# A change to a kernel

A Trainium2 kernel in Tile for eight cores. Each change is traced through the code before it is run; then its result is given, and at the end why.

## The inputs

From the reference program:

~~~python
kernel_name = 'mk_xattn_ffn_d1_seqx_r8_72e220'
~~~

The reference program's inputs, by name, type and shape, before any split over the cores:

~~~text
x: bfloat16 [64, 64, 128]
ctx_1024: bfloat16 [64, 64, 128]
mask_BxS2_ff1: bfloat16 [64, 64]
L0_xattn_wq: bfloat16 [128, 128]
L0_xattn_wk: bfloat16 [128, 128]
L0_xattn_wv: bfloat16 [128, 128]
L0_xattn_ln_gamma: bfloat16 [128]
L0_xattn_ln_beta: bfloat16 [128]
L0_xattn_dense_w: bfloat16 [128, 128]
L0_xattn_dense_b: bfloat16 [128]
L0_ffn_ln1_g: bfloat16 [128]
L0_ffn_ln1_b: bfloat16 [128]
L0_ffn_ln2_g: bfloat16 [128]
L0_ffn_ln2_b: bfloat16 [128]
L0_ffn_Wq: bfloat16 [128, 128]
L0_ffn_bq: bfloat16 [128]
L0_ffn_Wk: bfloat16 [128, 128]
L0_ffn_bk: bfloat16 [128]
L0_ffn_Wv: bfloat16 [128, 128]
L0_ffn_bv: bfloat16 [128]
L0_ffn_Wp: bfloat16 [128, 128]
L0_ffn_bp: bfloat16 [128]
L0_ffn_gate_W: bfloat16 [128, 8]
L0_ffn_gate_b: bfloat16 [8]
L0_ffn_exp_W1: bfloat16 [8, 128, 512]
L0_ffn_exp_b1: bfloat16 [8, 512]
L0_ffn_exp_W2: bfloat16 [8, 512, 128]
L0_ffn_exp_b2: bfloat16 [8, 128]
~~~

## The kernel

This version passes the check below.

~~~python
import concourse.tile as tile
from concourse import bass, mybir
from concourse.libnrt import PhysicalAddress, get_dma_mask_from_physical, logical_to_physical_core_id
from contextlib import ExitStack
BF = mybir.dt.bfloat16
HF = mybir.dt.float16
F32 = mybir.dt.float32
OP = mybir.AluOpType
AF = mybir.ActivationFunctionType
AX = mybir.AxisListType
def input_shard_spec():
    r = ("core_a", "core_b", "hbm")
    return {
        "x": (r, None, None),
        "ctx_1024": (r, None, None),
        "mask_BxS2_ff1": (r, None),
    }
def kernel(tc, ins, outs):
    nc = tc.nc
    V, A, G, S, T = nc.vector, nc.scalar, nc.gpsimd, nc.sync, nc.tensor
    out = outs[0]
    QS = 8 ** -0.5
    with ExitStack() as es:
        cp = es.enter_context(tc.sbuf_pool(name="const", bufs=1))
        wp = es.enter_context(tc.sbuf_pool(name="work", bufs=2))
        pp = es.enter_context(tc.psum_pool(name="ps", bufs=2))
        def const(shape, dt, name):
            return cp.tile(shape, dt, name=name)
        def work(shape, dt, name, bufs=4):
            return wp.tile(shape, dt, name=name, tag=name, bufs=bufs)
        GR = [(0, 2), (2, 2)]
        RB = [4, 3]
        OG = [(0, 2), (2, 1), (3, 1)]
        def ring(g):
            r = g % len(RB)
            return pp.tile([128, 512], F32, name=f"h{r}", tag=f"h{r}", bufs=RB[r])
        def rtr(g, dt=HF):
            return ring(g)[:].bitcast(dt)[:, 0:512]
        def aux():
            return pp.tile([128, 512], F32, name="aux", tag="aux", bufs=1)
        def flat(ap):
            return ap.rearrange("p a b -> p (a b)")
        def order(first, second):
            tc.add_manual_dep(second.ins, first.ins.name,
                              mybir.DependencyInfo(mybir.DependencyClass.NoSync, mybir.DependencyReason.DATA),
                              reason="activation tables")
        seg = {"tab": None, "ins": []}
        def act(*a, **k):
            i = A.activation(*a, **k)
            if seg["tab"] is not None:
                order(seg["tab"], i)
            seg["ins"].append(i)
            return i
        def table(name):
            t = A.preload_act_table_set(name)
            for x in seg["ins"]:
                order(x, t)
            seg["tab"], seg["ins"] = t, []
        es.enter_context(nc.allow_low_precision(reason="exact small integers"))
        x_sb = const([128, 4, 128], BF, "x_sb")
        c_sb = const([128, 4, 128], BF, "c_sb")
        wqkv = const([128, 3, 128], BF, "wqkv")
        dw = const([128, 128], BF, "dw")
        rowsA = const([8, 128], BF, "rowsA")
        g_rep = const([128, 128], BF, "g_rep")
        b_rep = const([128, 128], BF, "b_rep")
        S.dma_start(out=c_sb[:], in_=ins["ctx_1024"][:, :, :].rearrange("(c b) s d -> (b s) c d", b=2))
        S.dma_start(out=x_sb[:], in_=ins["x"][:, :, :].rearrange("(c b) s d -> (b s) c d", b=2))
        for i, n in ((0, "wq"), (1, "wk"), (2, "wv")):
            A.dma_start(out=wqkv[:, i, :], in_=ins["L0_xattn_" + n][:, :])
        S.dma_start(out=g_rep[:], in_=ins["L0_xattn_ln_gamma"][:].partition_broadcast(128))
        S.dma_start(out=b_rep[:], in_=ins["L0_xattn_ln_beta"][:].partition_broadcast(128))
        V.memset(rowsA[:], 0.0)
        S.dma_start(out=rowsA[0:1, :], in_=ins["L0_xattn_ln_beta"][:].unsqueeze(0))
        S.dma_start(out=rowsA[1:2, :], in_=ins["L0_xattn_dense_b"][:].unsqueeze(0))
        S.dma_start(out=rowsA[2:6, :], in_=ins["mask_BxS2_ff1"][:, :].rearrange("(c b) s -> c (b s)", b=2))
        A.dma_start(out=dw[:], in_=ins["L0_xattn_dense_w"][:, :])
        table("natural_log_exp_and_others")
        rowsB = const([8, 128], BF, "rowsB")
        for i, n in enumerate(["ln1_g", "ln1_b", "ln2_g", "ln2_b", "bq", "bk", "bv"]):
            S.dma_start(out=rowsB[i:i + 1, :], in_=ins["L0_ffn_" + n][:].unsqueeze(0))
        wB = const([128, 4, 128], BF, "wB")
        for i, n in enumerate(["Wq", "Wk", "Wv", "Wp"]):
            S.dma_start(out=wB[:, i, :], in_=ins["L0_ffn_" + n][:, :])
        bp = const([128, 128], BF, "bp")
        S.dma_start(out=bp[:], in_=ins["L0_ffn_bp"][:].partition_broadcast(128))
        b1r = const([32, 128], BF, "b1r")
        S.dma_start(out=b1r[:], in_=ins["L0_ffn_exp_b1"][:, :].rearrange("e (c p) -> (e c) p", p=128))
        gw = const([128, 8], BF, "gw")
        S.dma_start(out=gw[:], in_=ins["L0_ffn_gate_W"][:, :])
        gb = const([128, 8], BF, "gb")
        S.dma_start(out=gb[:], in_=ins["L0_ffn_gate_b"][:].partition_broadcast(128))
        eb2 = const([8, 128], BF, "eb2")
        S.dma_start(out=eb2[:], in_=ins["L0_ffn_exp_b2"][:, :])
        W1 = const([128, 8, 512], BF, "W1")
        W2 = const([128, 8, 4, 128], BF, "W2")
        for e in range(0, 8, 2):
            S.dma_start(out=W1[:, e:e + 2, :], in_=ins["L0_ffn_exp_W1"][e:e + 2, :, :].rearrange("e d h -> d e h"))
            S.dma_start(out=W2[:, e:e + 2, :, :], in_=ins["L0_ffn_exp_W2"][e:e + 2, :, :].rearrange("e (c p) d -> p e c d", p=128))
        on128 = const([128, 128], BF, "on128")
        V.memset(on128[:], 1.0 / 128)
        wz = const([128, 512], BF, "wz")
        V.memset(wz[:], 1.0)
        def warm(ps, n):
            for _ in range(n):
                T.matmul(ps[:, 0:512], on128[:], wz[:], start=True, stop=True, skip_group_check=True)
        ident = const([128, 128], BF, "ident")
        V.memset(ident[:], 0.0)
        G.affine_select(out=ident[:], in_=ident[:], compare_op=OP.not_equal, fill=1.0, base=0,
                        pattern=[[-1, 128]], channel_multiplier=1)
        idh = const([128, 128], HF, "idh")
        V.tensor_copy(idh[:], ident[:])
        CC = const([128, 2, 128], HF, "CC")
        V.tensor_scalar(CC[:, 0, :], ident[:], -1.0 / 128, None, op0=OP.add)
        V.tensor_tensor(CC[:, 1, :], CC[:, 0, :], g_rep[:], op=OP.mult)
        F = const([128, 4, 136], BF, "F")
        V.memset(F[:], 0.0)
        for b in range(2):
            sl = slice(64 * b, 64 * b + 64)
            G.affine_select(out=F[sl], in_=F[sl], compare_op=OP.not_equal, fill=1.0, base=8,
                            pattern=[[-128, 4], [-1, 136]], channel_multiplier=8)
        one1 = const([128, 128], BF, "one1")
        G.tensor_copy(one1[:], ident[:, 0:1].to_broadcast([128, 128]))
        def cbias(v, name):
            t = const([128, 1], F32, name)
            V.memset(t[:], v)
            return t
        e6 = cbias(1e-6, "e6")
        e5 = cbias(1e-5, "e5")
        e10 = cbias(1e-10, "e10")
        e11 = cbias(1e-11, "e11")
        mhalf = const([128, 2], F32, "mhalf")
        V.memset(mhalf[:], -0.5)
        vbdAf = [const([128, 288], HF, f"vbdA{c}") for c in range(4)]
        vabf = [const([128, 288], HF, f"vab{c}") for c in range(4)]
        vbdA = [t[:].rearrange("p (a b c) -> p a b c", a=2, b=16) for t in vbdAf]
        vab = [t[:].rearrange("p (a b c) -> p a b c", a=2, b=16) for t in vabf]
        for c in range(4):
            G.memset(vbdAf[c][:].bitcast(F32), 0.0)
            G.memset(vabf[c][:].bitcast(F32), 0.0)
        xT = const([128, 4, 128], BF, "xT")
        cT = const([128, 4, 128], BF, "cT")
        ps = aux()
        warm(ps, 6)
        ps = rtr(1, BF)
        for c in range(4):
            T.transpose(ps[:, c * 128:(c + 1) * 128], c_sb[:, c, :], ident[:])
        V.tensor_copy(flat(cT[:]), ps[:])
        ps = rtr(1, BF)
        for c in range(4):
            T.transpose(ps[:, c * 128:(c + 1) * 128], x_sb[:, c, :], ident[:])
        V.tensor_copy(flat(xT[:]), ps[:])
        T4 = const([128, 4, 128], HF, "T4")
        ps = ring(0)
        for i in (1, 2, 0):
            T.matmul(ps[:, i * 128:(i + 1) * 128], wqkv[:, i, :], CC[:, 0, :] if i == 0 else ident[:],
                     start=True, stop=True, skip_group_check=True)
        A.copy(flat(T4[:, 0:3, :]), ps[:, 0:384])
        wc = const([128, 4, 2, 128], HF, "wc")
        wcf = wc[:].rearrange("p w a b -> p (w a b)")
        pskv = ring(0)
        for i in (1, 2):
            T.matmul(pskv[:, (i - 1) * 256:i * 256], T4[:, i, :], flat(CC[:]), start=True, stop=True, skip_group_check=True)
        V.tensor_copy(wcf[:, 256:768], pskv[:])
        psq = ring(0)
        T.matmul(psq[:, 0:256], T4[:, 0, :], flat(CC[:]), start=True, stop=True, skip_group_check=True)
        A.copy(wcf[:, 0:256], psq[:, 0:256])
        px = ring(0)
        T.matmul(px[:], CC[:, 0, :], flat(xT[:]), start=True, stop=True)
        sqx = const([128, 512], BF, "sqx")
        A.activation(sqx[:], px[:], AF.Square, scale=1e-3)
        def prepD():
            ps = aux()
            T.matmul(ps[:, 0:128], dw[:], ident[:], start=True, stop=True)
            V.tensor_copy(T4[:, 3, :], ps[:, 0:128])
            ps = aux()
            T.matmul(ps[:, 0:256], T4[:, 3, :], flat(CC[:]), start=True, stop=True)
            A.copy(wcf[:, 768:1024], ps[:, 0:256])
            ps = aux()
            T.matmul(ps[0:1, 0:256], dbh[:], flat(CC[:]), start=True, stop=True)
            V.tensor_copy(dbr[0:1, :], ps[0:1, 0:256])
        ps = rtr(1, BF)
        T.transpose(ps[:, 0:8], rowsA[:], ident[0:8, 0:8])
        colA = const([128, 8], F32, "colA")
        V.tensor_copy(colA[:], ps[:, 0:8])
        betae = const([128, 1], F32, "betae")
        V.tensor_scalar(betae[:], colA[:, 0:1], 1e-6, None, op0=OP.add)
        dbh = const([128, 1], HF, "dbh")
        V.tensor_copy(dbh[:], ps[:, 1:2])
        em = colA[:, 2:6]
        em2 = const([128, 4], F32, "em2")
        V.tensor_mul(em2[:], em, em)
        dbr = const([128, 256], HF, "dbr")
        G.memset(dbr[:], 0.0)
        for c in range(4):
            for b in range(2):
                sl = slice(64 * b, 64 * b + 64)
                G.tensor_copy(vbdA[c][sl, b, :, 8:9], em[sl, c:c + 1].unsqueeze(2).to_broadcast([64, 16, 1]))
                V.tensor_scalar(vab[c][sl, b, :, 0:8], b_rep[sl, :].rearrange("p (h e) -> p h e", e=8), em2[sl, c:c + 1], None, op0=OP.mult)
        xb = const([128, 4, 128], F32, "xb")
        G.tensor_tensor(xb[:], x_sb[:], b_rep[:].unsqueeze(1).to_broadcast([128, 4, 128]), op=OP.add)
        bd = const([128, 16], BF, "bd")
        V.tensor_reduce(bd[:], ident[:].rearrange("p (h e) -> p h e", e=8), axis=AX.X, op=OP.add)
        mk1 = const([128, 64], BF, "mk1")
        G.memset(mk1[:], 0.0)
        for b in range(2):
            sl = slice(64 * b, 64 * b + 64)
            G.affine_select(out=mk1[sl], in_=mk1[sl], compare_op=OP.is_ge, fill=-1e30, base=0,
                            pattern=[[-1, 64]], channel_multiplier=1)
        RF = [const([128, 4, 64], BF, f"RF{c}") for c in range(4)]
        for c in range(4):
            G.memset(flat(RF[c][:]).bitcast(F32), 0.0)
        G.affine_select(out=RF[0][64:128], in_=RF[0][64:128], compare_op=OP.is_ge, fill=-1e30, base=0,
                        pattern=[[0, 4], [1, 64]], channel_multiplier=-1)
        for c in range(1, 4):
            G.tensor_copy(RF[c][64:128], RF[0][64:128])
        I2 = const([128, 64], BF, "I2")
        V.tensor_tensor(I2[:], ident[:, 0:64], ident[:, 64:128], op=OP.add)
        li = const([32, 4, 2], BF, "li")
        V.tensor_reduce(li[:], ident[0:32, 0:32].rearrange("p (b j i) -> p i b j", b=2, j=4), axis=AX.X, op=OP.add)
        jm = const([32, 4], BF, "jm")
        V.tensor_reduce(jm[:], ident[0:32, 0:32].rearrange("p (b j i) -> p j b i", b=2, j=4), axis=AX.XY, op=OP.add)
        mi = const([128, 4], F32, "mi")
        V.tensor_reduce(mi[:], ident[:].rearrange("p (j i e) -> p i j e", j=4, i=4), axis=AX.XY, op=OP.add)
        L = const([128, 4, 2, 64], BF, "L")
        G.memset(L[:].rearrange("p a b c -> p (a b c)").bitcast(F32), 0.0)
        G.tensor_copy(L[0:32], li[:].unsqueeze(3).to_broadcast([32, 4, 2, 64]))
        G.tensor_copy(L[64:128], ident[64:128, 64:128].unsqueeze(1).unsqueeze(1).to_broadcast([64, 4, 2, 64]))
        bm = const([128, 2], BF, "bm")
        V.memset(bm[:], 0.0)
        V.memset(bm[0:64, 0:1], 1.0)
        V.memset(bm[64:128, 1:2], 1.0)
        Qm = const([128, 4, 512], HF, "Qm")
        G.memset(flat(Qm[:]).bitcast(F32), 0.0)
        Ki = const([128, 4, 512], HF, "Ki")
        vbdBf = [const([128, 288], HF, f"vbdB{c}") for c in range(4)]
        vbdB = [t[:].rearrange("p (a b c) -> p a b c", a=16, b=2) for t in vbdBf]
        for c in range(4):
            G.memset(vbdBf[c][:].bitcast(F32), 0.0)
            G.memset(vbdB[c][0:64, :, 0, 8:9], 1.0)
            G.memset(vbdB[c][64:128, :, 1, 8:9], 1.0)
        att = const([128, 4, 16, 8], HF, "att")
        aT = const([128, 8, 16, 4], HF, "aT")
        x1a = const([128, 4, 128], F32, "x1a")
        h0 = const([128, 4, 128], F32, "h0")
        n1T = const([128, 4, 128], HF, "n1T")
        x2 = const([128, 4, 128], F32, "x2")
        n2T = const([128, 4, 128], HF, "n2T")
        acc = const([128, 4, 128], F32, "acc")
        wf = const([128, 4, 8], F32, "wf")
        NG = len(GR)
        osb = [const([128, n, 128], BF, f"osb{g}") for g, (c0, n) in enumerate(OG)]
        every = [const([128, 8, n * 128], BF, f"every{g}") for g, (c0, n) in enumerate(OG)]
        for g in range(len(OG)):
            G.memset(flat(every[g][:]).bitcast(F32), 0.0)
        colB = const([128, 8], F32, "colB")
        bqs = const([128, 1], F32, "bqs")
        b1c = const([128, 32], F32, "b1c")
        def prepB():
            ps = aux()[:].bitcast(BF)
            T.transpose(ps[:, 0:7], rowsB[0:7, :], ident[0:7, 0:7])
            V.tensor_copy(colB[:, 0:7], ps[:, 0:7])
            G.tensor_scalar(bqs[:], colB[:, 4:5], QS, None, op0=OP.mult)
            ps = aux()[:].bitcast(BF)
            T.transpose(ps[:, 0:32], b1r[:], ident[0:32, 0:32])
            V.tensor_copy(b1c[:], ps[:, 0:32])
        qT = const([128, 512], HF, "qT")
        qn = const([128, 512], HF, "qn")
        def tok(g):
            c0, n = GR[g]
            return slice(128 * c0, 128 * (c0 + n)), 128 * n
        def phaseQ(g):
            sl, N = tok(g)
            xh = flat(xT[:])[:, sl]
            pq = ring(g)
            T.matmul(pq[:, 0:N], wc[:, 0, 0, :], xh, start=True, stop=True, skip_group_check=True)
            sq = work([128, N], BF, f"sq{N}")
            A.activation(sq[:], pq[:, 0:N], AF.Square)
            if N == 128:
                pqg = pq[:, 256:384]
            else:
                pqg = ring(g)[:, 0:N]
            T.matmul(pqg, wc[:, 0, 1, :], xh, start=True, stop=True, skip_group_check=True)
            T.matmul(pq[:, N:2 * N], on128[:], sqx[:, sl], start=True, stop=False, skip_group_check=True)
            T.matmul(pq[:, N:2 * N], on128[:], sq[:], start=False, stop=True, skip_group_check=True)
            rq = work([128, N], F32, f"rq{N}")
            act(rq[:], pq[:, N:2 * N], AF.Ln, bias=e11[:])
            act(rq[:], rq[:], AF.Exp, scale=-0.5)
            V.tensor_tensor(qn[:, sl], pqg, rq[:], op=OP.mult)
            V.tensor_scalar(qT[:, sl], qn[:, sl], betae[:], 1e-6, op0=OP.add, op1=OP.max)
        SA = [None] * NG
        def phaseA0(g):
            c0, n = GR[g]
            ss = work([128, n, 2], F32, f"ss{n}")
            rs = work([128, n, 2], F32, f"rs{n}")
            rv = work([128, n], F32, f"rv{n}")
            pk_ = []
            for k in range(n):
                ps = ring(g)
                pk_.append(ps)
                T.matmul(ps[:, 0:512], cT[:, c0 + k, :], wcf[:, 256:768], start=True, stop=True)
                junk = work([128, 128], BF, "junk")
                A.activation(junk[:], ps[:, 0:128], AF.Square, accum_out=ss[:, k, 0:1])
                A.activation(junk[:], ps[:, 256:384], AF.Square, accum_out=ss[:, k, 1:2])
            act(rs[:], ss[:], AF.Ln, scale=1.0 / 128, bias=e6[:])
            act(rs[:], rs[:], AF.Exp, scale=-0.5)
            V.tensor_tensor(rv[:], rs[:, :, 1], em2[:, c0:c0 + n], op=OP.mult)
            SA[g] = (rs, rv, pk_)
        def phaseA1(g):
            c0, n = GR[g]
            rs, rv, pk_ = SA[g]
            for k in range(n):
                c = c0 + k
                ps = pk_[k]
                kp = work([128, 128], HF, "kp")
                V.scalar_tensor_tensor(kp[:], ps[:, 128:256], rs[:, k, 0:1], b_rep[:], op0=OP.mult, op1=OP.add)
                V.tensor_scalar(kp[:], kp[:], 0.0, 1e-6, op0=OP.max, op1=OP.add)
                va = vbdA[c]
                for b in range(2):
                    sl = slice(64 * b, 64 * b + 64)
                    A.activation(va[sl, b, :, 0:8], ps[sl, 384:512].rearrange("p (h e) -> p h e", e=8), AF.Copy, scale=rv[sl, k:k + 1])
                pk = ring(g)
                T.matmul(pk[:, 0:288], kp[:], vabf[c][:], start=True, stop=False)
                T.matmul(pk[:, 0:288], kp[:], vbdAf[c][:], start=False, stop=True)
                kvb = work([128, 2, 16, 9], HF, "kvb")
                V.tensor_tensor(kvb[:], pk[:, 0:288].rearrange("p (a h e) -> p a h e", a=2, h=16),
                                bd[:].unsqueeze(1).unsqueeze(3).to_broadcast([128, 2, 16, 9]), op=OP.mult)
                kvf = kvb[:].rearrange("p b h e -> p b (h e)")
                pn = ring(g)
                for b in range(2):
                    T.matmul(pn[64 * b:64 * b + 64, 0:144], qT[:, 128 * c + 64 * b:128 * c + 64 * b + 64], kvf[:, b, :],
                             start=True, stop=True, skip_group_check=True)
                pnv = pn[:, 0:144].rearrange("p (h e) -> p h e", h=16)
                z = work([128, 16], F32, "z")
                V.tensor_scalar(z[:], pnv[:, :, 8], 1e-6, None, op0=OP.add)
                V.reciprocal(z[:], z[:])
                V.tensor_tensor(att[:, c, :, :], pnv[:, :, 0:8],
                                z[:].unsqueeze(2).to_broadcast([128, 16, 8]), op=OP.mult)
        def phaseA2(g):
            c0, n = GR[g]
            w = 16 * n
            pa = [ring(g), ring(g)]
            for m in range(4):
                for e in range(8):
                    for b in range(2):
                        sl = slice(64 * b, 64 * b + 64)
                        T.matmul(pa[b][:, m * w:(m + 1) * w], F[sl, m, 8 - e:136 - e], att[sl, c0:c0 + n, :, e],
                                 start=(e == 0), stop=(e == 7), skip_group_check=True)
            for b in range(2):
                dst = aT[:].rearrange("p (c b) h n -> p c b h n", b=2)[:, c0:c0 + n, b]
                src = pa[b][:, 0:4 * w].rearrange("p (n b h) -> p b h n", n=4, b=n)
                if b:
                    V.tensor_copy(dst, src)
                else:
                    A.copy(dst, src)
        def phaseA3(g):
            c0, n = GR[g]
            s2 = work([128, n], F32, f"s2{n}")
            pd = ring(g)
            for k in range(n):
                c = c0 + k
                o = 256 * k
                T.matmul(pd[:, o:o + 256], one1[:], dbr[:], start=True, stop=False, skip_group_check=True)
                T.matmul(pd[:, o:o + 256], aT[:, 2 * c:2 * c + 2, :, :].rearrange("p b h n -> p (b h n)"),
                         wcf[:, 768:1024], start=False, stop=True, skip_group_check=True)
            for k in range(n):
                junk = work([128, 128], BF, "junk")
                A.activation(junk[:], pd[:, 256 * k:256 * k + 128], AF.Square, accum_out=s2[:, k:k + 1])
            r2 = work([128, n], F32, f"r2{n}")
            act(r2[:], s2[:], AF.Ln, scale=1.0 / 128, bias=e6[:])
            act(r2[:], r2[:], AF.Exp, scale=-0.5)
            for k in range(n):
                c = c0 + k
                V.scalar_tensor_tensor(x1a[:, c, :], pd[:, 256 * k + 128:256 * k + 256], r2[:, k:k + 1], xb[:, c, :], op0=OP.mult, op1=OP.add)
        def stats(src, g, name):
            c0, n = GR[g]
            mv = work([128, n, 2], F32, f"mv{name}{n}")
            for k in range(n):
                st = work([128, 6], F32, "st" + name)
                V.bn_stats(st[:], src[:, c0 + k, :])
                V.bn_aggr(mv[:, k, :], st[:])
            return mv
        def phaseB0(g):
            c0, n = GR[g]
            sl, N = tok(g)
            mv = stats(x1a, g, "b")
            rr = work([128, 2, n], F32, f"rrb{n}")
            act(rr[:, 0, :], mv[:, :, 1], AF.Ln, scale=1.0 + 1e-5, bias=e10[:])
            act(rr[:, 1, :], mv[:, :, 1], AF.Ln, bias=e5[:])
            act(rr[:], rr[:], AF.Exp, scale=-0.5)
            n1 = work([128, n, 128], HF, f"n1{n}", bufs=2)
            pt = rtr(g)
            for k in range(n):
                c = c0 + k
                V.tensor_scalar(n1[:, k, :], x1a[:, c, :], mv[:, k, 0:1], rr[:, 0, k:k + 1], op0=OP.subtract, op1=OP.mult)
                G.tensor_scalar(h0[:, c, :], x1a[:, c, :], mv[:, k, 0:1], rr[:, 1, k:k + 1], op0=OP.subtract, op1=OP.mult)
                G.tensor_tensor(h0[:, c, :], h0[:, c, :], bp[:], op=OP.add)
                T.transpose(pt[:, 128 * k:128 * k + 128], n1[:, k, :], idh[:])
            A.activation(flat(n1T[:])[:, sl], pt[:, 0:N], AF.Identity, scale=colB[:, 0:1], bias=colB[:, 1:2])
        def phaseB1(g):
            c0, n = GR[g]
            sl, N = tok(g)
            n1h = flat(n1T[:])[:, sl]
            pq = ring(g)
            T.matmul(pq[:, N:2 * N], wB[:, 1, :], n1h, start=True, stop=True, skip_group_check=True)
            T.matmul(pq[:, 0:N], wB[:, 0, :], n1h, start=True, stop=True, skip_group_check=True)
            kT = work([128, N], HF, f"kT{N}", bufs=2)
            V.tensor_scalar(kT[:], pq[:, N:2 * N], colB[:, 5:6], None, op0=OP.add)
            for i in range(4):
                V.tensor_scalar(Ki[:, i, sl], kT[:], mi[:, i:i + 1], None, op0=OP.mult)
            for j in range(4):
                ps_ = slice(32 * j, 32 * j + 32)
                A.activation(Qm[ps_, j, sl], pq[ps_, 0:N], AF.Identity, scale=QS, bias=bqs[ps_, :])
            if n == 1:
                pv = pq[:, 256:384]
            else:
                pv = ring(g)[:, 0:N]
            for k in range(n):
                T.matmul(pv[:, 128 * k:128 * k + 128], n1T[:, c0 + k, :], wB[:, 2, :], start=True, stop=True, skip_group_check=True)
            for k in range(n):
                vb = vbdB[c0 + k]
                for b in range(2):
                    rs_ = slice(64 * b, 64 * b + 64)
                    A.copy(vb[rs_, :, b, 0:8], pv[rs_, 128 * k:128 * k + 128].rearrange("p (h e) -> p h e", h=16))
        Pt = [None] * 4
        nbs = [None] * 4
        gof = [g for g, (c0, n) in enumerate(GR) for _ in range(n)]
        def phaseSa(c):
            nm = work([128, 16], BF, "nm")
            for hh in range(2):
                s1 = ring(gof[c])
                for jj in range(2):
                    for b in range(2):
                        t0 = c * 128 + 64 * b
                        T.matmul(s1[64 * b:64 * b + 64, jj * 256:jj * 256 + 256],
                                 Qm[:, 2 * hh + jj, t0:t0 + 64], Ki[:, :, t0:t0 + 64], start=(jj == 0), stop=False, skip_group_check=True)
                for b in range(2):
                    T.matmul(s1[64 * b:64 * b + 64, :], ident[:, 64 * b:64 * b + 64], mk1[:].unsqueeze(1).to_broadcast([128, 8, 64]),
                             start=False, stop=True, skip_group_check=True)
                V.tensor_reduce(nm[:, 8 * hh:8 * hh + 8], s1[:].rearrange("p (h k) -> p h k", h=8), axis=AX.X, op=OP.max, negate=True)
            nb = work([128, 2, 16], BF, "nb")
            V.tensor_tensor(nb[:], nm[:].unsqueeze(1).to_broadcast([128, 2, 16]), bm[:].unsqueeze(2).to_broadcast([128, 2, 16]), op=OP.mult)
            nbs[c] = (nb, s1)
        def phaseSb(c):
            nb, pr = nbs[c]
            T.matmul(pr[0:32, 0:64], flat(nb[:]), I2[:], start=True, stop=True, skip_group_check=True)
            R = RF[c]
            V.tensor_tensor(R[0:32], pr[0:32, 0:64].unsqueeze(1).to_broadcast([32, 4, 64]),
                            jm[:].unsqueeze(2).to_broadcast([32, 4, 64]), op=OP.mult)
            P = work([128, 4, 4, 64], HF, "P", bufs=4)
            s2s = []
            for ii in range(2):
                s2 = ring(gof[c])
                s2s.append(s2)
                for i2 in range(2):
                    for b in range(2):
                        t0 = c * 128 + 64 * b
                        T.matmul(s2[64 * b:64 * b + 64, i2 * 256:i2 * 256 + 256],
                                 Ki[:, 2 * ii + i2, t0:t0 + 64], Qm[:, :, t0:t0 + 64], start=(i2 == 0), stop=False, skip_group_check=True)
            for ii in range(2):
                for i2 in range(2):
                    for b in range(2):
                        T.matmul(s2s[ii][64 * b:64 * b + 64, i2 * 256:(i2 + 1) * 256], L[:, 2 * ii + i2, b, :], flat(R[:]),
                                 start=False, stop=True, skip_group_check=True)
                act(P[:, 2 * ii:2 * ii + 2, :, :].rearrange("p a b c -> p (a b c)"), s2s[ii][:], AF.Exp)
            Pt[c] = P
        def phasePV(c):
            P, vb = Pt[c], vbdB[c]
            g = gof[c]
            po = ring(g)
            for h in range(16):
                j, i = h // 4, h % 4
                T.matmul(po[0:64, h * 18:(h + 1) * 18], P[:, i, j, :], vb[:, h, :, :].rearrange("p a b -> p (a b)"),
                         start=True, stop=True, skip_group_check=True)
            pov = po[0:64, 0:288].rearrange("p (h b e) -> p h b e", h=16, b=2)
            rz = work([64, 2, 16], F32, "rz")
            V.reciprocal(rz[:], pov[:, :, :, 8].rearrange("p h b -> p b h"))
            y = work([64, 2, 16, 8], HF, "y")
            V.tensor_tensor(y[:], pov[:, :, :, 0:8].rearrange("p h b e -> p b h e"), rz[:].unsqueeze(3).to_broadcast([64, 2, 16, 8]), op=OP.mult)
            pt = rtr(g)
            for b in range(2):
                T.transpose(pt[:, 64 * b:64 * b + 64], y[:, b, :, :].rearrange("p h e -> p (h e)"), idh[0:64, 0:64])
            yT = work([128, 128], HF, "yT")
            A.activation(yT[:], pt[:, 0:128], AF.Identity, bias=colB[:, 6:7])
            pp_ = ring(g)
            T.matmul(pp_[:, 0:128], yT[:], wB[:, 3, :], start=True, stop=True)
            V.tensor_tensor(x2[:, c, :], pp_[:, 0:128], h0[:, c, :], op=OP.add)
        S12 = [None] * NG
        def phaseCa(g):
            c0, n = GR[g]
            sl, N = tok(g)
            mv = stats(x2, g, "c")
            ve = work([128, n], F32, f"vec{n}")
            G.tensor_scalar(ve[:], mv[:, :, 1], 1e-5, None, op0=OP.add)
            rr = work([128, n], F32, f"rrc{n}")
            G.tensor_tensor(rr[:], ve[:], mhalf[:, 0:n], op=OP.pow)
            n2 = work([128, n, 128], HF, f"n2{n}", bufs=2)
            pt = rtr(g)
            for k in range(n):
                V.tensor_scalar(n2[:, k, :], x2[:, c0 + k, :], mv[:, k, 0:1], rr[:, k:k + 1], op0=OP.subtract, op1=OP.mult)
                T.transpose(pt[:, 128 * k:128 * k + 128], n2[:, k, :], idh[:])
            V.tensor_scalar(flat(n2T[:])[:, sl], pt[:, 0:N], colB[:, 2:3], colB[:, 3:4], op0=OP.mult, op1=OP.add)
            s12 = work([128, n, 128], F32, f"s12{n}", bufs=2)
            G.tensor_tensor(s12[:], x1a[:, c0:c0 + n, :], x2[:, c0:c0 + n, :], op=OP.add)
            S12[g] = s12
        def phaseCb(g):
            c0, n = GR[g]
            h = slice(c0, c0 + n)
            pg = ring(g)
            for k in range(n):
                T.matmul(pg[:, 8 * k:8 * k + 8], n2T[:, c0 + k, :], gw[:], start=True, stop=True, skip_group_check=True)
            lgt = work([128, n, 8], F32, f"lgt{n}")
            V.tensor_tensor(lgt[:], pg[:, 0:8 * n].rearrange("p (a b) -> p a b", a=n), gb[:].unsqueeze(1).to_broadcast([128, n, 8]), op=OP.add)
            m8 = work([128, n, 8], F32, f"m8{n}")
            for k in range(n):
                V.max(m8[:, k, :], lgt[:, k, :])
            ww = work([128, 2, n], F32, f"ww{n}")
            dd = work([128, n], F32, f"dd{n}")
            V.tensor_tensor(dd[:], m8[:, :, 0], m8[:, :, 1], op=OP.subtract)
            act(ww[:, 0, :], dd[:], AF.Tanh, scale=0.5)
            V.tensor_scalar(ww[:, 1, :], ww[:, 0, :], -0.5, 0.5, op0=OP.mult, op1=OP.add)
            t1 = work([128, n, 8], F32, f"t1{n}")
            t2 = work([128, n, 8], F32, f"t2{n}")
            if n == 1:
                V.tensor_scalar(t1[:, 0, :], lgt[:, 0, :], m8[:, 0, 0:1], ww[:, 0, 0:1], op0=OP.is_ge, op1=OP.mult)
                V.tensor_scalar(t2[:, 0, :], lgt[:, 0, :], m8[:, 0, 1:2], ww[:, 1, 0:1], op0=OP.is_ge, op1=OP.mult)
            else:
                bc = [128, n, 8]
                V.tensor_tensor(t1[:], lgt[:], m8[:, :, 0:1].to_broadcast(bc), op=OP.is_ge)
                V.tensor_tensor(t1[:], t1[:], ww[:, 0, :].unsqueeze(2).to_broadcast(bc), op=OP.mult)
                V.tensor_tensor(t2[:], lgt[:], m8[:, :, 1:2].to_broadcast(bc), op=OP.is_ge)
                V.tensor_tensor(t2[:], t2[:], ww[:, 1, :].unsqueeze(2).to_broadcast(bc), op=OP.mult)
            V.tensor_tensor(wf[:, h, :], t1[:], t2[:], op=OP.add)
            wb = work([128, n, 8], HF, f"wb{n}")
            G.tensor_copy(wb[:], wf[:, h, :])
            pt = rtr(g)
            for k in range(n):
                T.transpose(pt[0:8, 128 * k:128 * k + 128], wb[:, k, :], idh[:])
            wT = work([8, 128 * n], HF, f"wT{n}", bufs=2)
            A.copy(wT[:], pt[0:8, 0:128 * n])
            pb = ring(g)
            for k in range(n):
                T.matmul(pb[:, 128 * k:128 * k + 128], wT[:, 128 * k:128 * k + 128], eb2[:], start=True, stop=True, skip_group_check=True)
            V.tensor_tensor(acc[:, h, :], pb[:, 0:128 * n].rearrange("p (a b) -> p a b", a=n), S12[g][:], op=OP.add)
        mcount = [0]
        cnt = [0] * 4
        og = [(g, c - c0) for g, (c0, n) in enumerate(OG) for c in range(c0, c0 + n)]
        wide = [False]
        def mring():
            r = mcount[0] if wide[0] else 0
            mcount[0] += 1
            return ring(r)
        def moe(e, c0, n):
            N = 128 * n
            n2h = flat(n2T[:])[:, 128 * c0:128 * c0 + N]
            mid = work([128, 4, N], HF, f"mid{N}", bufs=3)
            per = 2 if n < 4 else 1
            for hp in range(4 // per):
                pm = mring()
                for k in range(per):
                    hc = per * hp + k
                    T.matmul(pm[:, N * k:N * k + N], W1[:, e, hc * 128:(hc + 1) * 128], n2h, start=True, stop=True, skip_group_check=True)
                for k in range(per):
                    hc = per * hp + k
                    act(mid[:, hc, :], pm[:, N * k:N * k + N], AF.Gelu, bias=b1c[:, 4 * e + hc:4 * e + hc + 1])
            py = mring()
            for k in range(n):
                for hc in range(4):
                    T.matmul(py[:, k * 128:(k + 1) * 128], mid[:, hc, k * 128:(k + 1) * 128], W2[:, e, hc, :],
                             start=(hc == 0), stop=(hc == 3), skip_group_check=True)
            for k in range(n):
                c = c0 + k
                cnt[c] += 1
                dst = osb[og[c][0]][:, og[c][1], :] if cnt[c] == 8 else acc[:, c, :]
                V.scalar_tensor_tensor(dst, py[:, k * 128:(k + 1) * 128], wf[:, c, e:e + 1], acc[:, c, :], op0=OP.mult, op1=OP.add)
        of = out[:, :, :].flatten().rearrange("(r c p d) -> c p r d", r=8, c=4, p=128)
        cc = es.enter_context(tc.collective(replica_groups=[list(range(8))], shared_outs=[t[:] for t in every], sems=len(OG)))
        def gather(g):
            c0, n = OG[g]
            for arm in tc.SwitchCoreId([mybir.EngineType.Pool], n=256):
                me = arm.logical % 8
                base = arm.logical - me
                dst = logical_to_physical_core_id(base, arm.node_id_4)
                if me != 0:
                    src = logical_to_physical_core_id(arm.logical, arm.node_id_4)
                    pa = PhysicalAddress.from_phys(dst, node_id=arm.node_id_4)
                    cc.remote_dma(every[g][:, me, :], flat(osb[g][:]), remote_sem=cc.sems[g], pid=pa.pnc,
                                  routing_id=pa.rid, dma_engine_mask=get_dma_mask_from_physical(src, dst))
                else:
                    cc.wait_entry_barrier(synchronizes=[every[g][:]])
                    k = sum(get_dma_mask_from_physical(logical_to_physical_core_id(base + r, arm.node_id_4), dst).bit_count()
                            for r in range(1, 8))
                    cc.wait_inc(cc.sems[g], k, acquire=[every[g][:]])
            ev = every[g][:].rearrange("p r (c d) -> p r c d", c=n)
            for k in range(n):
                S.dma_start(out=of[c0 + k, :, 0, :], in_=osb[g][:, k, :])
            for k in range(n):
                (A if k else S).dma_start(out=of[c0 + k, :, 1:8, :], in_=ev[:, 1:8, k, :])
        phaseA0(0)
        phaseQ(0)
        prepD()
        phaseA1(0)
        phaseA0(1)
        phaseQ(1)
        phaseA2(0)
        phaseA3(0)
        prepB()
        phaseA1(1)
        phaseB0(0)
        phaseA2(1)
        phaseB1(0)
        phaseA3(1)
        phaseSa(0)
        phaseB0(1)
        phaseSa(1)
        phaseSb(0)
        phaseB1(1)
        phasePV(0)
        phaseSb(1)
        phaseSa(2)
        phasePV(1)
        phaseSa(3)
        phaseSb(2)
        phaseCa(0)
        phaseSb(3)
        table("gelu_and_others")
        phasePV(2)
        phasePV(3)
        phaseCb(0)
        phaseCa(1)
        moe(0, 0, 2)
        phaseCb(1)
        wide[0] = True
        moe(0, 2, 2)
        moe(1, 0, 4)
        moe(2, 0, 4)
        moe(3, 0, 4)
        moe(4, 0, 4)
        moe(5, 0, 4)
        moe(6, 0, 2)
        moe(7, 0, 2)
        gather(0)
        moe(6, 2, 2)
        moe(7, 2, 1)
        gather(1)
        moe(7, 3, 1)
        gather(2)
~~~

## The check

Each version is built for the chip and then run in the instruction-level simulator with its race detector on. The run must end, and the outputs must be finite and agree with the reference within bounds. A version can fail by a data race, a semaphore race, a deadlock, NaN or inf, wrong values, a read of memory that it has not written, or a refusal by the build. The simulator fills memory that was never written with NaN and refuses most reads of bytes that still belong to an earlier tile. Tile gives a tile its slot at its first write; tiles of one tag take their slots in the order in which the code first writes them, while other ready work may be reordered; a deadlock over slots is found when the kernel is built.

## Change 1, to the kernel above

~~~diff
--- before.py
+++ after.py
@@ -30,7 +30,7 @@
             return wp.tile(shape, dt, name=name, tag=name, bufs=bufs)
         GR = [(0, 2), (2, 2)]
         RB = [4, 3]
-        OG = [(0, 2), (2, 1), (3, 1)]
+        OG = [(0, 2), (2, 2)]
         def ring(g):
             r = g % len(RB)
             return pp.tile([128, 512], F32, name=f"h{r}", tag=f"h{r}", bufs=RB[r])
@@ -84,6 +84,9 @@
             S.dma_start(out=wB[:, i, :], in_=ins["L0_ffn_" + n][:, :])
         bp = const([128, 128], BF, "bp")
         S.dma_start(out=bp[:], in_=ins["L0_ffn_bp"][:].partition_broadcast(128))
+        b1z = const([128, 512], BF, "b1z")
+        G.memset(b1z[:], 0.0)
+        S.dma_start(out=b1z[0:8, :], in_=ins["L0_ffn_exp_b1"][:, :])
         b1r = const([32, 128], BF, "b1r")
         S.dma_start(out=b1r[:], in_=ins["L0_ffn_exp_b1"][:, :].rearrange("e (c p) -> (e c) p", p=128))
         gw = const([128, 8], BF, "gw")
@@ -161,17 +164,17 @@
         pskv = ring(0)
         for i in (1, 2):
             T.matmul(pskv[:, (i - 1) * 256:i * 256], T4[:, i, :], flat(CC[:]), start=True, stop=True, skip_group_check=True)
-        V.tensor_copy(wcf[:, 256:768], pskv[:])
+        wc_i = V.tensor_copy(wcf[:, 256:768], pskv[:])
         psq = ring(0)
         T.matmul(psq[:, 0:256], T4[:, 0, :], flat(CC[:]), start=True, stop=True, skip_group_check=True)
         A.copy(wcf[:, 0:256], psq[:, 0:256])
         px = ring(0)
-        T.matmul(px[:], CC[:, 0, :], flat(xT[:]), start=True, stop=True)
+        px_i = T.matmul(px[:], CC[:, 0, :], flat(xT[:]), start=True, stop=True)
         sqx = const([128, 512], BF, "sqx")
         A.activation(sqx[:], px[:], AF.Square, scale=1e-3)
         def prepD():
             ps = aux()
-            T.matmul(ps[:, 0:128], dw[:], ident[:], start=True, stop=True)
+            order(last["A0"], T.matmul(ps[:, 0:128], dw[:], ident[:], start=True, stop=True))
             V.tensor_copy(T4[:, 3, :], ps[:, 0:128])
             ps = aux()
             T.matmul(ps[:, 0:256], T4[:, 3, :], flat(CC[:]), start=True, stop=True)
@@ -180,7 +183,7 @@
             T.matmul(ps[0:1, 0:256], dbh[:], flat(CC[:]), start=True, stop=True)
             V.tensor_copy(dbr[0:1, :], ps[0:1, 0:256])
         ps = rtr(1, BF)
-        T.transpose(ps[:, 0:8], rowsA[:], ident[0:8, 0:8])
+        order(px_i, T.transpose(ps[:, 0:8], rowsA[:], ident[0:8, 0:8]))
         colA = const([128, 8], F32, "colA")
         V.tensor_copy(colA[:], ps[:, 0:8])
         betae = const([128, 1], F32, "betae")
@@ -196,7 +199,7 @@
             for b in range(2):
                 sl = slice(64 * b, 64 * b + 64)
                 G.tensor_copy(vbdA[c][sl, b, :, 8:9], em[sl, c:c + 1].unsqueeze(2).to_broadcast([64, 16, 1]))
-                V.tensor_scalar(vab[c][sl, b, :, 0:8], b_rep[sl, :].rearrange("p (h e) -> p h e", e=8), em2[sl, c:c + 1], None, op0=OP.mult)
+                order(wc_i, V.tensor_scalar(vab[c][sl, b, :, 0:8], b_rep[sl, :].rearrange("p (h e) -> p h e", e=8), em2[sl, c:c + 1], None, op0=OP.mult))
         xb = const([128, 4, 128], F32, "xb")
         G.tensor_tensor(xb[:], x_sb[:], b_rep[:].unsqueeze(1).to_broadcast([128, 4, 128]), op=OP.add)
         bd = const([128, 16], BF, "bd")
@@ -255,15 +258,31 @@
             G.memset(flat(every[g][:]).bitcast(F32), 0.0)
         colB = const([128, 8], F32, "colB")
         bqs = const([128, 1], F32, "bqs")
+        NP = 4
+        W1g = const([128, NP, 512], HF, "W1g")
+        M2 = const([128, 128], HF, "M2")
+        n2T1 = const([128, 4, 128], HF, "n2T1")
+        sel = const([128, NP, 128], BF, "sel")
+        G.tensor_scalar(sel[:], ident[:, 0:NP].unsqueeze(2).to_broadcast([128, NP, 128]), 1.0 / 128, None, op0=OP.mult)
         b1c = const([128, 32], F32, "b1c")
         def prepB():
             ps = aux()[:].bitcast(BF)
-            T.transpose(ps[:, 0:7], rowsB[0:7, :], ident[0:7, 0:7])
+            order(last["A1"], T.transpose(ps[:, 0:7], rowsB[0:7, :], ident[0:7, 0:7]))
             V.tensor_copy(colB[:, 0:7], ps[:, 0:7])
             G.tensor_scalar(bqs[:], colB[:, 4:5], QS, None, op0=OP.mult)
             ps = aux()[:].bitcast(BF)
-            T.transpose(ps[:, 0:32], b1r[:], ident[0:32, 0:32])
+            order(last["A1"], T.transpose(ps[:, 0:32], b1r[:], ident[0:32, 0:32]))
             V.tensor_copy(b1c[:], ps[:, 0:32])
+            dcol = const([128, 1], F32, "dcol")
+            G.tensor_tensor(dcol[:], colB[:, 3:4], colB[:, 2:3], op=OP.subtract)
+            G.tensor_scalar(dcol[:], dcol[:], 1.0 / 128, None, op0=OP.mult)
+            G.tensor_scalar(M2[:], ident[:], colB[:, 2:3], dcol[:], op0=OP.mult, op1=OP.add)
+        def prepW1(e, q):
+            sl = slice(256 * q, 256 * q + 256)
+            ps = aux()
+            T.matmul(ps[:, 0:256], M2[:], W1[:, e, sl], start=True, stop=False)
+            T.matmul(ps[:, 0:256], sel[:, e, :], b1z[:, sl], start=False, stop=True)
+            A.copy(W1g[:, e, sl], ps[:, 0:256])
         qT = const([128, 512], HF, "qT")
         qn = const([128, 512], HF, "qn")
         def tok(g):
@@ -289,6 +308,7 @@
             V.tensor_tensor(qn[:, sl], pqg, rq[:], op=OP.mult)
             V.tensor_scalar(qT[:, sl], qn[:, sl], betae[:], 1e-6, op0=OP.add, op1=OP.max)
         SA = [None] * NG
+        last = {}
         def phaseA0(g):
             c0, n = GR[g]
             ss = work([128, n, 2], F32, f"ss{n}")
@@ -298,7 +318,7 @@
             for k in range(n):
                 ps = ring(g)
                 pk_.append(ps)
-                T.matmul(ps[:, 0:512], cT[:, c0 + k, :], wcf[:, 256:768], start=True, stop=True)
+                last["A0"] = T.matmul(ps[:, 0:512], cT[:, c0 + k, :], wcf[:, 256:768], start=True, stop=True)
                 junk = work([128, 128], BF, "junk")
                 A.activation(junk[:], ps[:, 0:128], AF.Square, accum_out=ss[:, k, 0:1])
                 A.activation(junk[:], ps[:, 256:384], AF.Square, accum_out=ss[:, k, 1:2])
@@ -328,7 +348,7 @@
                 kvf = kvb[:].rearrange("p b h e -> p b (h e)")
                 pn = ring(g)
                 for b in range(2):
-                    T.matmul(pn[64 * b:64 * b + 64, 0:144], qT[:, 128 * c + 64 * b:128 * c + 64 * b + 64], kvf[:, b, :],
+                    last["A1"] = T.matmul(pn[64 * b:64 * b + 64, 0:144], qT[:, 128 * c + 64 * b:128 * c + 64 * b + 64], kvf[:, b, :],
                              start=True, stop=True, skip_group_check=True)
                 pnv = pn[:, 0:144].rearrange("p (h e) -> p h e", h=16)
                 z = work([128, 16], F32, "z")
@@ -384,16 +404,19 @@
             c0, n = GR[g]
             sl, N = tok(g)
             mv = stats(x1a, g, "b")
-            rr = work([128, 2, n], F32, f"rrb{n}")
-            act(rr[:, 0, :], mv[:, :, 1], AF.Ln, scale=1.0 + 1e-5, bias=e10[:])
-            act(rr[:, 1, :], mv[:, :, 1], AF.Ln, bias=e5[:])
+            rr = work([128, n], F32, f"rrb{n}")
+            act(rr[:], mv[:, :, 1], AF.Ln, scale=1.0 + 1e-5, bias=e10[:])
             act(rr[:], rr[:], AF.Exp, scale=-0.5)
+            vh = work([128, n], F32, f"vh{n}")
+            G.tensor_scalar(vh[:], mv[:, :, 1], 1e-5, None, op0=OP.add)
+            rh = work([128, n], F32, f"rh{n}")
+            G.tensor_tensor(rh[:], vh[:], mhalf[:, 0:n], op=OP.pow)
             n1 = work([128, n, 128], HF, f"n1{n}", bufs=2)
             pt = rtr(g)
             for k in range(n):
                 c = c0 + k
-                V.tensor_scalar(n1[:, k, :], x1a[:, c, :], mv[:, k, 0:1], rr[:, 0, k:k + 1], op0=OP.subtract, op1=OP.mult)
-                G.tensor_scalar(h0[:, c, :], x1a[:, c, :], mv[:, k, 0:1], rr[:, 1, k:k + 1], op0=OP.subtract, op1=OP.mult)
+                V.tensor_scalar(n1[:, k, :], x1a[:, c, :], mv[:, k, 0:1], rr[:, k:k + 1], op0=OP.subtract, op1=OP.mult)
+                G.tensor_scalar(h0[:, c, :], x1a[:, c, :], mv[:, k, 0:1], rh[:, k:k + 1], op0=OP.subtract, op1=OP.mult)
                 G.tensor_tensor(h0[:, c, :], h0[:, c, :], bp[:], op=OP.add)
                 T.transpose(pt[:, 128 * k:128 * k + 128], n1[:, k, :], idh[:])
             A.activation(flat(n1T[:])[:, sl], pt[:, 0:N], AF.Identity, scale=colB[:, 0:1], bias=colB[:, 1:2])
@@ -499,6 +522,7 @@
             for k in range(n):
                 V.tensor_scalar(n2[:, k, :], x2[:, c0 + k, :], mv[:, k, 0:1], rr[:, k:k + 1], op0=OP.subtract, op1=OP.mult)
                 T.transpose(pt[:, 128 * k:128 * k + 128], n2[:, k, :], idh[:])
+            V.tensor_scalar(flat(n2T1[:])[:, sl], pt[:, 0:N], 1.0, None, op0=OP.add)
             V.tensor_scalar(flat(n2T[:])[:, sl], pt[:, 0:N], colB[:, 2:3], colB[:, 3:4], op0=OP.mult, op1=OP.add)
             s12 = work([128, n, 128], F32, f"s12{n}", bufs=2)
             G.tensor_tensor(s12[:], x1a[:, c0:c0 + n, :], x2[:, c0:c0 + n, :], op=OP.add)
@@ -506,7 +530,7 @@
         def phaseCb(g):
             c0, n = GR[g]
             h = slice(c0, c0 + n)
-            pg = ring(g)
+            pg = aux()
             for k in range(n):
                 T.matmul(pg[:, 8 * k:8 * k + 8], n2T[:, c0 + k, :], gw[:], start=True, stop=True, skip_group_check=True)
             lgt = work([128, n, 8], F32, f"lgt{n}")
@@ -533,12 +557,12 @@
             V.tensor_tensor(wf[:, h, :], t1[:], t2[:], op=OP.add)
             wb = work([128, n, 8], HF, f"wb{n}")
             G.tensor_copy(wb[:], wf[:, h, :])
-            pt = rtr(g)
+            pt = aux()[:].bitcast(HF)
             for k in range(n):
                 T.transpose(pt[0:8, 128 * k:128 * k + 128], wb[:, k, :], idh[:])
             wT = work([8, 128 * n], HF, f"wT{n}", bufs=2)
             A.copy(wT[:], pt[0:8, 0:128 * n])
-            pb = ring(g)
+            pb = aux()
             for k in range(n):
                 T.matmul(pb[:, 128 * k:128 * k + 128], wT[:, 128 * k:128 * k + 128], eb2[:], start=True, stop=True, skip_group_check=True)
             V.tensor_tensor(acc[:, h, :], pb[:, 0:128 * n].rearrange("p (a b) -> p a b", a=n), S12[g][:], op=OP.add)
@@ -552,15 +576,19 @@
             return ring(r)
         def moe(e, c0, n):
             N = 128 * n
-            n2h = flat(n2T[:])[:, 128 * c0:128 * c0 + N]
+            prep = e < NP and n < 4
+            n2h = flat((n2T1 if prep else n2T)[:])[:, 128 * c0:128 * c0 + N]
+            w = W1g if prep else W1
             mid = work([128, 4, N], HF, f"mid{N}", bufs=3)
             per = 2 if n < 4 else 1
             for hp in range(4 // per):
                 pm = mring()
                 for k in range(per):
                     hc = per * hp + k
-                    T.matmul(pm[:, N * k:N * k + N], W1[:, e, hc * 128:(hc + 1) * 128], n2h, start=True, stop=True, skip_group_check=True)
-                for k in range(per):
+                    T.matmul(pm[:, N * k:N * k + N], w[:, e, hc * 128:(hc + 1) * 128], n2h, start=True, stop=True, skip_group_check=True)
+                if prep:
+                    act(flat(mid[:, per * hp:per * hp + per, :]), pm[:], AF.Gelu)
+                for k in range(0 if prep else per):
                     hc = per * hp + k
                     act(mid[:, hc, :], pm[:, N * k:N * k + N], AF.Gelu, bias=b1c[:, 4 * e + hc:4 * e + hc + 1])
             py = mring()
@@ -598,50 +626,57 @@
                 (A if k else S).dma_start(out=of[c0 + k, :, 1:8, :], in_=ev[:, 1:8, k, :])
         phaseA0(0)
         phaseQ(0)
-        prepD()
-        phaseA1(0)
         phaseA0(1)
         phaseQ(1)
+        phaseA1(0)
+        prepD()
         phaseA2(0)
+        phaseA1(1)
         phaseA3(0)
         prepB()
-        phaseA1(1)
         phaseB0(0)
+        prepW1(0, 0)
         phaseA2(1)
+        prepW1(0, 1)
+        phaseA3(1)
         phaseB1(0)
-        phaseA3(1)
+        prepW1(1, 0)
         phaseSa(0)
+        prepW1(1, 1)
         phaseB0(1)
+        phaseSb(0)
+        prepW1(2, 0)
         phaseSa(1)
-        phaseSb(0)
         phaseB1(1)
+        prepW1(2, 1)
+        phaseSb(1)
         phasePV(0)
-        phaseSb(1)
+        prepW1(3, 0)
         phaseSa(2)
         phasePV(1)
+        phaseSb(2)
+        prepW1(3, 1)
         phaseSa(3)
-        phaseSb(2)
         phaseCa(0)
         phaseSb(3)
         table("gelu_and_others")
         phasePV(2)
+        moe(0, 0, 2)
         phasePV(3)
         phaseCb(0)
+        moe(1, 0, 2)
         phaseCa(1)
-        moe(0, 0, 2)
+        moe(2, 0, 2)
         phaseCb(1)
         wide[0] = True
-        moe(0, 2, 2)
-        moe(1, 0, 4)
-        moe(2, 0, 4)
-        moe(3, 0, 4)
+        moe(3, 0, 2)
         moe(4, 0, 4)
         moe(5, 0, 4)
-        moe(6, 0, 2)
-        moe(7, 0, 2)
+        moe(6, 0, 4)
+        moe(7, 0, 4)
         gather(0)
-        moe(6, 2, 2)
-        moe(7, 2, 1)
+        moe(0, 2, 2)
+        moe(1, 2, 2)
+        moe(2, 2, 2)
+        moe(3, 2, 2)
         gather(1)
-        moe(7, 3, 1)
-        gather(2)
~~~

### Trace

1. The hunks in the diff's order.
- `OG` goes to two groups, `(0, 2)` and `(2, 2)`; `osb`, `every` and `cc.sems` follow its length.
- `b1z` is new: memset, then rows 0:8 loaded by DMA.
- `wc_i` and `px_i` are kept, and `order` is added on the `prepD`, `rowsA`, `vab` and `prepB` instructions.
- `W1g`, `M2`, `n2T1`, `sel`, `dcol` and `prepW1` are new; `prepW1` uses the one `aux` slot.
- `last` records the latest A0 and A1 matmuls.
- `phaseB0` splits `rr`: `rh` for `h0` now comes from GpSimd `pow`.
- `phaseCa` also writes `n2T1`.
- `phaseCb` moves `pg`, `pt` and `pb` from the ring to `aux`.
- `moe` gains a `prep` path with `W1g`, `n2T1` and one Gelu over 512 columns.
- The driver list is reordered.

2. Does the new grouping break the gather? `every[0]` and `every[1]` are [128, 8, 256] bf16, 4096 bytes per partition each, where 4096 + 2048 + 2048 stood before. `og` maps c = 0..3 to (0,0), (0,1), (1,0), (1,1). `n=256` in `SwitchCoreId` and the `k` wait formula are untouched. Both gathers are called, so both semaphores are used. The total is unchanged.

3. Do the output chunks reach `cnt[c] == 8` before their gather? For c = 0 and 1: calls with e = 0, 1, 2, 3 at n = 2, then 4 to 7 at n = 4, which makes eight before `gather(0)`. For c = 2 and 3: 4 to 7 at n = 4, then 0 to 3 at `(e, 2, 2)`, which makes eight before `gather(1)`. Each expert is counted once per chunk.

4. Do the added order edges make a cycle? `prepD` is called after `phaseA0(1)`, so `last["A0"]` is that phase's second matmul. `last["A1"]` is set by `phaseA1(1)`, called before `prepB`. `px_i` and `wc_i` are created above their users. Every edge points from earlier to later code. `last = {}` runs before any call, and the closures look it up only when called.

5. Can tag `h1`, with 3 slots, lock? Its first writes run `pk_[0]`, `pk_[1]` in `phaseA0(1)`, then `pq` and `pqg` in `phaseQ(1)`. The fourth, `pqg`, needs `pk_[0]` back. That tile's last readers are `kp` and the `va` activations of `phaseA1(1)`, k = 0. They need `rs`, `rv` and `b_rep`, none of which depends on `pqg`, so they are ready work and can go ahead. `pk` then follows `pqg` in tag order and takes a later freed slot. No cycle appears.

6. Can the single `aux` slot lock? Each `aux` tile of `prepW1` and `phaseCb` is read out before the next one is written: `pg` by `lgt`, `pt` by `wT`, `pb` by `acc`. The chain is linear and closes.

7. Is the folded weight right? `M2[p, m]` is gamma_p on the diagonal plus (beta_p − gamma_p)/128 everywhere. The matmul gives `W1g[m]` = gamma_m W1[m] + (1/128)Σ(beta − gamma)W1, plus b1/128 through `sel[:, e, :]`. The moving operand is n2 + 1, whose sum over 128 features is 128 up to rounding, since n2 has zero mean. The sum is then gamma·n2·W1 + beta·W1 + b1. `b1z` is zero below row 8, and `sel` picks row e for e = 0..3. The algebra agrees.

8. Operand legality: GpSimd touches `ident`, `colB`, `mv`, `mhalf` and `vh`, all SBUF; the Trainium skill's PSUM page bars that engine from PSUM, and none of these is there. `ps[:, 0:256]` in `prepW1` is 1 KiB of a 2 KiB bank. In the `prep` path `pm` holds 2 × 256 fp32, one whole bank, and the Gelu reads all of it.

9. Do the moved attention phases keep writers first? `prepD` precedes `phaseA3(0)`; `prepB` precedes `phaseB0(0)` and `prepW1(0, 0)`; `phaseB1(1)` precedes `phaseSa(2)`; `phaseSb(c)` precedes `phasePV(c)` for all four chunks. `prepW1(e, 0)` and `(e, 1)` cover columns 0:512 for e = 0..3 before any `moe`.

10. Now the moe calls against their inputs. The new list reads `phasePV(2)`, `moe(0, 0, 2)`, `phasePV(3)`, `phaseCb(0)`, `moe(1, 0, 2)`. `moe(0, 0, 2)` ends with `V.scalar_tensor_tensor(dst, py[...], wf[:, c, e:e + 1], acc[:, c, :], op0=OP.mult, op1=OP.add)` for c = 0 and 1, e = 0. `cnt` is 1, so `dst` is `acc[:, c, :]`. Who writes `wf` and `acc` before this?

11. `wf` has one writer: `V.tensor_tensor(wf[:, h, :], t1[:], t2[:], op=OP.add)` in `phaseCb`. `acc` is first written by `V.tensor_tensor(acc[:, h, :], pb[...], S12[g][:], op=OP.add)` at the end of `phaseCb`. Neither has a memset. `phaseCb(0)` is called after `moe(0, 0, 2)`, whereas the passing code called it before. So the first moe reads `wf[:, 0:2, 0]` and `acc[:, 0:2, :]` with no earlier write in code order.

12. Could a reorder save it? Dependencies are taken in the order in which the instructions are written. The later `phaseCb(0)` writes therefore become write-after-read on moe's accesses and are held behind them. The read comes first on every schedule. Were it allowed to go on, the later `acc` write would also throw away expert 0's term.

13. The other moe calls: `moe(1, 0, 2)` to `moe(3, 0, 2)` follow `phaseCb(0)`; the n = 4 calls and `moe(0, 2, 2)` to `moe(3, 2, 2)` follow `phaseCb(1)`, which fills c = 2 and 3. Only the first call is misplaced.

14. Forecast: slots, edges and algebra hold, but the read of never-written `wf` and `acc` in `moe(0, 0, 2)` is certain. It should be reported as a read of unwritten memory before any NaN or wrong value reaches an output.

Verdict before the run: it reads memory that it has not written, or goes out of bounds (chance of passing: 3 in 100).

### Result

The version read memory that it had not written, or went out of bounds.

~~~text
concourse.bass_interp.WorkerFailure: Worker process crashed during simulation: 1 (exit code 1), 2 (exit code 1), 3 (exit code 1), 4 (exit code 1), 5 (exit code 1), 6 (exit code 1), 7 (exit code 1), 8 (exit code 1)
Worker 1 raised RuntimeError: Attempt to read data for sbuf tensor acc_344 (id: 79) accessed memory that's uninitialized
(The other workers' errors are in this exception's `raised`, and on stderr.)
~~~

## Trying a fix

Steps 10 and 11 name the fault: the message's uninitialized `acc_344` is the `acc` that `moe(0, 0, 2)` adds to before `phaseCb(0)` writes it. The repair must put `phaseCb(0)` first, which also covers `wf`; a memset would still lose expert 0's term.

~~~diff
--- before.py
+++ after.py
@@ -662,7 +662,7 @@
         table("gelu_and_others")
         phasePV(2)
+        phaseCb(0)
         moe(0, 0, 2)
         phasePV(3)
-        phaseCb(0)
         moe(1, 0, 2)
         phaseCa(1)
~~~

`phaseCb(0)` needs only `n2T` and `S12[0]` from `phaseCa(0)`, called earlier, and its PSUM tiles come from `aux`, so the order of first writes in `h0`, `h1` and `aux` stays as it was. Then `wf` and `acc` for chunks 0 and 1 exist before every expert reads them. What remains is risk the stop hid: the folded fp16 weights' rounding, the n = 4 experts and the two gathers were never compared. Chance of passing: 89 in 100.

The patched version passed the check.

The run confirms the order of calls as the whole fault in the simulator; the patched version was not run on a chip. The patch cures it: `wf` and `acc` for chunks 0 and 1 now have their producer ahead of the first expert. It gives up the placing of `moe(0, 0, 2)` before the gate and keeps it ahead of `phasePV(3)`.

## Why change 1 failed

Tile derives dependencies from the order in which accesses are traced. In straight code like this kernel's, outside a run-time loop, a tracked writer traced after a reader of the same bytes is held behind that read and cannot feed it, so a running sum needs its first writer earlier in the code. Before the change, the call order `phaseCb(0)`, then `moe(0, 0, 2)`, supplied this.

A chip would be harmed too (not run): by the code, stale bytes are read, and chunks 0 and 1 lose expert 0 although `cnt` reaches 8.

The trace in hindsight. The forecast was right. Steps 10 to 12 decided it, and they hold.

Step 5 overstates one thing: "The fourth, `pqg`, needs `pk_[0]` back". The readers of `pq`, the `sq` Square and the Ln, do not wait for `pqg` either, and the matmuls filling `pq[:, N:2 * N]` need only `on128`, `sqx` and `sq` as operands, so `pq` can also be released. Step 5 also starts the tag too late: the three `rtr(1, BF)` tiles of the setup, for `c_sb`, `x_sb` and `rowsA`, are written on `h1` before `pk_[0]`. Their copies into `cT`, `xT`, `colA` and `dbh` free them without waiting for `pqg`, so its conclusion stands.

The pass of the patched version, which keeps the order of first writes within `h0`, `h1` and `aux`, bears out that the slots of steps 5 and 6 and the order edges of step 4 close. It also shows the folded weights of step 7 within the check's bounds.

To carry over. When calls are reordered to interleave phases, list for each accumulation the call that first writes its accumulator and weights, and check that this call still comes earlier in the code, since Tile's tracked dependencies keep a read ahead of a write traced after it.
